# A change to a kernel

A Trainium2 kernel in raw Bass. Each change is traced through the code before it is run; then its result is given, and at the end why.

## The inputs

From the reference program:

~~~python
kernel_name = 'mk_gnn_resnorm_d4_gnn_r8_3b2ffe'
~~~

The reference program's inputs, by name, type and shape:

~~~text
x: float32 [6250, 256]
src: int32 [100000]
dst: int32 [100000]
edge_type_16: int32 [100000]
edge_type_8: int32 [100000]
L0_gnn_w1: float32 [256, 256]
L0_gnn_b1: float32 [256]
L0_gnn_g1: float32 [256]
L0_gnn_beta1: float32 [256]
L0_gnn_wr: float32 [256, 256]
L0_gnn_br: float32 [256]
L0_gnn_wroot: float32 [256, 256]
L0_gnn_w2: float32 [256, 256]
L0_gnn_b2: float32 [256]
L0_gnn_g2: float32 [256]
L0_gnn_beta2: float32 [256]
L1_gnn_W_rel: float32 [3, 8, 256, 256]
L1_gnn_W_root: float32 [3, 256, 256]
L1_gnn_bias: float32 [3, 256]
L2_gnn_relvectors: float32 [16, 256]
L2_gnn_w_ih: float32 [768, 256]
L2_gnn_w_hh: float32 [768, 256]
L2_gnn_b_ih: float32 [768]
L2_gnn_b_hh: float32 [768]
L3_gnn_W: float32 [256, 256]
L3_gnn_att_src: float32 [4, 64]
L3_gnn_att_dst: float32 [4, 64]
L3_gnn_bias: float32 [256]
L3_gnn_ln_gamma: float32 [256]
L3_gnn_ln_beta: float32 [256]
~~~

## The kernel

This version passes the check below. Parts that the changes do not touch are left out, as marked.

~~~python
from contextlib import ExitStack
import concourse.bass as bass
from concourse import mybir
F32 = mybir.dt.float32
BF16 = mybir.dt.bfloat16
I32 = mybir.dt.int32
ALU = mybir.AluOpType
ACT = mybir.ActivationFunctionType
AX = mybir.AxisListType.X
P = 128
N, D, E = 6250, 256, 100000
NT = -(-N // P)
NP = NT * P
LAST = N - (NT - 1) * P
EC = -(-E // P)
ELAST = E - (P - 1) * EC
TU = 7
TI = NT // TU
U = 16
HALF = U // 2
MAXCH = (P * EC + (NT + 1) * (P - 1)) // P
CI = -(-MAXCH // U)
NCH = CI * U
NB = NT + 1
SU = 16
SI = EC // SU
SREST = EC - SI * SU
# ... lines 28 to 31 left out
KD = D // P
# ... lines 33 to 38 left out
NPH = 8
assert NT == TU * TI and NCH == U * CI
class Link:
    def __init__(self, eng, sem):
        self.eng, self.sem, self.base, self.n = eng, sem, 0, 0
# ... lines 44 to 47 left out
    def enter(self, i, per_trip):
        self.outer, self.per_trip = self.base + self.n, per_trip
        self.base, self.n = self.outer + per_trip * i, 0
    def leave(self, trips):
        assert self.n == self.per_trip, self.n
        self.base, self.n = self.outer + self.per_trip * trips, 0
def program(nc, a, out):
    ctx = ExitStack()
    with ctx:
        def sb(name, shape, dt=F32):
            return ctx.enter_context(nc.sbuf_tensor(name, shape, dt))
        def sem(name):
            return ctx.enter_context(nc.semaphore(name))
        def dram(name, shape, dt=F32):
            return nc.dram_tensor(name, shape, dt, kind="Internal").ap()
        slots_d = dram("slots_d", [P * NCH, 4], I32)
# ... lines 64 to 67 left out
        X = sb("X", [P, NT, D])
        A = sb("A", [P, NT, W3])
        Y = sb("Y", [P, NT * D])
        Y3 = Y[:, :].rearrange("p (t d) -> p t d", d=D)
        edges = sb("edges", [P, 4, NCH], I32)
# ... lines 73 to 76 left out
        bucket_of = sb("bucket_of", [1, NCH], I32)
# ... lines 78 to 86 left out
        idx = sb("idx", [P, U], I32)
# ... lines 88 to 93 left out
        payload = gflat[:, 0:4 * EC].rearrange("p (e w) -> p e w", w=4).bitcast(I32)
        payload_f = gflat[:, 0:4 * EC].rearrange("p (e w) -> p e w", w=4)
        loaded = gflat[:, 0:4 * NCH].rearrange("p (c w) -> p c w", w=4).bitcast(I32)
        slot_row = gflat[:, 4 * EC:5 * EC].bitcast(I32)
        at0 = 5 * EC
        sc_idx = gflat[:, at0:at0 + SU].bitcast(I32)
        sc_pay = gflat[:, at0 + SU:at0 + 5 * SU].rearrange("p (u w) -> p u w", w=4).bitcast(I32)
# ... lines 101 to 104 left out
        chunk_no = aflat[:, 11 * EC:11 * EC + NCH]
        bucket_f = aflat[:, 12 * EC + 64:12 * EC + 64 + NCH]
# ... lines 107 to 112 left out
        wroot1 = Y[:, o1:o1 + L1 * KD * D].rearrange("p (l k d) -> p l k d", l=L1, k=KD)
# ... lines 114 to 143 left out
        w3 = Y[:, 0:KD * D].rearrange("p (k d) -> p k d", k=KD)
        o3 = KD * D
        att_s, att_t, bias3, gamma3, beta3 = (Y[:, o3 + k * D:o3 + (k + 1) * D] for k in range(5))
# ... lines 147 to 172 left out
        stats = sflat[:, 0:NT * 6].rearrange("p (t s) -> p t s", s=6)
        mv = sflat[:, NT * 6:NT * 8].rearrange("p (t s) -> p t s", s=2)
        mean_b, scale_b = stage[:, 0, :], stage[:, 1, :]
        out0 = oh[:, :, :].rearrange("p (s q) n -> p s (q n)", s=2)
        s_dve = sem("s_dve")
        s_pool = sem("s_pool")
        s_const = sem("s_const")
# ... lines 180 to 186 stand in the diff
        s_turn_w = sem("s_turn_w")
        s_wt = sem("s_wt")
        s_cnt = sem("s_cnt")
        s_tot = sem("s_tot")
        s_slot = sem("s_slot")
        s_blank = sem("s_blank")
        s_blank_d = sem("s_blank_d")
        s_sc = [sem(f"s_sc{k}") for k in range(2)]
# ... lines 195 to 198 left out
        s_turn = [sem(f"s_turn{k}") for k in range(NPH)]
        s_turned = [sem(f"s_turned{k}") for k in range(NPH)]
        s_prod = [sem(f"s_prod{k}") for k in range(NPH)]
        s_evac = [sem(f"s_evac{k}") for k in range(NPH)]
# ... lines 203 to 206 left out
        s_sq_used = sem("s_sq_used")
        s_h = sem("s_h")
        s_out0 = [sem(f"s_out0{k}") for k in range(2)]
        s_table = sem("s_table")
        s_var = sem("s_var")
        s_root = sem("s_root")
        s_acc0 = sem("s_acc0")
        s_x = sem("s_x")
        s_idx = [sem(f"s_idx{k}") for k in range(2)]
        s_g = [sem(f"s_g{k}") for k in range(U)]
        s_issue = sem("s_issue")
# ... lines 218 to 224 stand in the diff
        s_rel_act = sem("s_rel_act")
        s_rel_out = [sem(f"s_rel_out{k}") for k in range(2)]
        s_w2 = sem("s_w2")
        s_turn_w2 = sem("s_turn_w2")
        s_gru_w = sem("s_gru_w")
        s_rz = sem("s_rz")
# ... lines 231 to 234 left out
        s_w3 = sem("s_w3")
        s_att_row = sem("s_att_row")
        s_att_out = [sem(f"s_att_out{k}") for k in range(2)]
        s_logit = sem("s_logit")
        s_diag = sem("s_diag")
# ... lines 240 to 242 left out
        s_maxed = sem("s_maxed")
# ... lines 244 to 251 left out
        s_wr = sem("s_wr")
# ... lines 253 to 261 left out
        def all_rows(v):
            return v.rearrange("(o d) -> o d", o=1).broadcast_to([P, v.shape[0]])
        def over_tiles(v):
            return v.rearrange("p (o d) -> p o d", o=1).broadcast_to([P, NT, D])
        def tile_at(v, t, width=D):
            return v[:, bass.ds(t, 1), 0:width].rearrange("p o d -> p (o d)")
        def node_rows(table):
            return table.rearrange("(t p) d -> p t d", p=P)
        def before(j):
            return j if j == 0 else j - 1
        out_uses = [TI * ((TU + 1) // 2), TI * (TU // 2)]
        @block.sync
        def _(sp):
            sp.wait_ge(s_edge_pad, 4)
            for k, v in enumerate(edge_in):
                sp.dma_start(tmp(k, I32)[0:P - 1, :], v[0:(P - 1) * EC].rearrange("(p e) -> p e", e=EC))\
                    .then_inc(s_edge_in, 16)
                sp.dma_start(tmp(k, I32)[P - 1:P, 0:ELAST], v[(P - 1) * EC:E].rearrange("(o e) -> o e", o=1))\
                    .then_inc(s_edge_in, 16)
            for k, n in enumerate(mat0):
                sp.dma_start(nat0[:, k], a[n].rearrange("(b p) d -> p b d", p=P)).then_inc(s_w0, 16)
# ... lines 283 to 310 stand in the diff
                                 .rearrange("r p d -> p r d")).then_inc(s_wrel[layer], 16)
            load_wrel(0)
            load_wrel(1)
            for layer in range(L1):
# ... lines 315 to 328 stand in the diff
                sp.dma_start(nat2[:, k], a[n].rearrange("(b p) d -> p b d", p=P)).then_inc(s_w2, 16)
# ... lines 330 to 340 stand in the diff
                for j in range(TU):
                    sp.wait_ge(s_att_row, TU * i + j + 1)
                    sp.dma_start(att_d[bass.ds((TU * i + j) * P, P), :], att_row[:, j % 2, :])\
# ... lines 344 to 351 stand in the diff
            sp.wait_ge(s_out, 32)
        @block.gpsimd
        def _(pool):
            link = Link(pool, s_pool)
            pool.memset(tmp(0, I32), NT * P).then_inc(s_edge_pad, 1)
            for k in range(1, 4):
# ... lines 358 to 364 left out
            pool.iota(chunk_no, pattern=[[1, NCH]], base=0, channel_multiplier=0,
                      allow_small_or_imprecise_dtypes=True).then_inc(s_const, 1)
            pool.memset(ones[:, :], 1.0).then_inc(s_const, 1)
            pool.memset(X[:, NT - 1, :], 0.0).then_inc(s_x_pad, 1)
            link(pool.memset(blank, 0))
            pool.memset(blank.bitcast(F32)[:, :, 2:3], float(P)).then_inc(s_blank, 1)
            pool.wait_ge(s_slot, 1)
            pool.wait_ge(s_blank_d, 16)
            def scatter(k, s):
                pool.indirect_dma_start(
# ... lines 375 to 391 stand in the diff
            link(pool.tensor_copy(sc_pay[:, 0:SREST, :], payload[:, SU * SI:EC, :]))
            for k in range(SREST):
                scatter(k, s_scat)
            pool.wait_ge(s_scat, 16 * SREST)
            pool.dma_start(loaded, slots_d.rearrange("(p c) w -> p c w", p=P)).then_inc(s_edges, 16)
            def gathers(order, table, width, free, ahead):
                with pool.Fori(0, CI) as i:
                    for j in range(U):
                        if j % HALF == 0:
                            pool.wait_ge(s_idx[j // HALF], 16 * (CI * order + i + 1))
                        pool.wait_ge(free, ahead + U * i + j + 1)
                        pool.sem_inc(s_issue, 1)
                        pool.indirect_dma_start(
# ... lines 405 to 422 stand in the diff
        def _(act):
            def copy(o, v):
# ... lines 425 to 445 stand in the diff
            roots = [0]
            def root(v):
                roots[0] += 1
                act.wait_ge(s_var, roots[0])
                act.activation(v, v, ACT.Sqrt).then_inc(s_root, 1)
# ... lines 451 to 459 stand in the diff
            root(scale_b)
            act.wait_ge(s_h, 1)
            turn_tiles(1, lambda b, t: copy(stage[:, b, :], tile_at(Y3, t)))
            act.wait_ge(s_edges, 16)
            for w in range(4):
                act.copy(edges[:, w, :], loaded[:, :, w]).then_inc(s_planes, 1)
            act.wait_ge(s_add, U + NCH)
# ... lines 467 to 471 left out
            act.wait_ge(s_x, 1)
            for layer in range(L1):
                if layer:
                    act.wait_ge(s_add, U + NCH * (1 + layer))
                def rel_rows(i, j):
                    for q in (1, 3):
# ... lines 478 to 484 stand in the diff
                    turn_tiles(3, lambda b, t: copy(stage[:, b, :], tile_at(X, t)), rel_rows)
                else:
                    turn_tiles(3 + layer, lambda b, t: act.activation(stage[:, b, :], tile_at(A, t), ACT.Relu),
                               rel_rows)
            root(mv[:, :, 1])
            for k in range(2):
                for h in range(KD):
                    act.wait_ge(s_turn_w2, KD * k + h + 1)
                    copy(wt2[:, k, h, 0:512], ps[:, 2 * h, :])
                    copy(wt2[:, k, h, 512:G3], ps[:, 2 * h + 1, 0:G3 - 512]).then_inc(s_gru_w, 1)
            act.wait_ge(s_turn_w2, 2 * KD + 1)
            copy(relvec_t, ps[:, 4, 0:KD * R2].rearrange("p (k r) -> p k r", k=KD)).then_inc(s_gru_w, 1)
            act.wait_ge(s_turn_w2, 2 * KD + 2)
            copy(rel_gates[:, 0:512], ps[0:R2, 5, :])
# ... lines 499 to 505 stand in the diff
            with act.Fori(0, TI) as i:
                put2(i, 0)
# ... lines 508 to 515 stand in the diff
                    act.wait_ge(s_rz, TU * i + j + 1)
                    act.activation(gates, gates, ACT.Sigmoid).then_inc(s_gates, 1)
                    act.wait_ge(s_cand, TU * i + j + 1)
                    act.activation(nn, inn, ACT.Tanh).then_inc(s_tanh, 1)
            root(mv[:, :, 1])
            act.wait_ge(s_x, 3)
            turn_tiles(7, lambda b, t: copy(stage[:, b, :], tile_at(X, t)))
            with act.Fori(0, CI) as i:
                for j in range(U):
                    act.wait_ge(s_g[j], 16 * (CI * 5 + i + 1))
# ... lines 526 to 528 left out
                    ins.then_inc(s_diag, 1)
            act.wait_ge(s_shift, 1)
            act.activation(ex_l, t_l, ACT.Exp).then_inc(s_self, 1)
            with act.Fori(0, CI) as i:
# ... lines 533 to 541 left out
                        act.activation(wrow[:, j % 4, D:W3], lg[:, j % 4, 2, :], ACT.Exp).then_inc(s_ex, 1)
            root(mv[:, :, 1])
            root(mv[:, :, 1])
        @block.tensor
        def _(pe):
            pe.sem_inc(s_mm, U)
# ... lines 548 to 553 stand in the diff
                for b in range(KD):
                    for k in range(KD):
                        at = (b * KD + k) * P
                        ins = pe.transpose(ps[:, w, at:at + P], nat0[:, w, b, k * P:(k + 1) * P], ident[:, :])
                ins.then_inc(s_turn_w, 1)
# ... lines 559 to 565 stand in the diff
                    ins.then_inc(s_turn[ph], 1)
                with pe.Fori(0, TI) as i:
                    turn(i, 0)
# ... lines 569 to 575 stand in the diff
                    ins = pe.matmul(o, turned[:, b, k * P:(k + 1) * P], w[:, k, :], start=(k == 0), stop=(k == KD - 1))
# ... lines 577 to 583 stand in the diff
                pe.wait_ge(s_y, k + 1)
                pe.matmul(ps[:, 4, 0:D], ones[:, :], Y3[:, 0, :], start=True, stop=False, skip_group_check=True)
                with pe.Fori(0, (NT - 1) // 8) as i:
                    for j in range(8):
                        ins = pe.matmul(ps[:, 4, 0:D], ones[:, :], tile_at(Y3, 8 * i + j + 1), start=False,
                                        stop=(j == 7), skip_group_check=True)
                pe.drain().then_inc(s_sum, 1)
                pe.wait_ge(s_sq, NT * k + 1)
                pe.matmul(ps[:, 5, 0:D], ones[:, :], turned[:, 0, :], start=True, stop=False,
                          skip_group_check=True).then_inc(s_sq_used, 1)
                for j in range(1, TU):
                    pe.wait_ge(s_sq, NT * k + j + 1)
                    pe.matmul(ps[:, 5, 0:D], ones[:, :], turned[:, j % 2, :], start=False, stop=(j == TU - 1),
                              skip_group_check=True).then_inc(s_sq_used, 1)
                with pe.Fori(1, TI) as i:
                    for j in range(TU):
                        pe.wait_ge(s_sq, NT * k + TU * i + j + 1)
                        pe.matmul(ps[:, 5, 0:D], ones[:, :], turned[:, j % 2, :], start=False, stop=(j == TU - 1),
                                  skip_group_check=True).then_inc(s_sq_used, 1)
                pe.drain().then_inc(s_sum, 1)
            def sums(order, width):
                with pe.Fori(0, CI) as i:
                    for j in range(U):
                        c = NCH * order + U * i + j
                        pe.wait_ge(s_oh, c + 1)
                        pe.wait_ge(s_g[j], 16 * (CI * order + i + 1))
                        pe.wait_ge(s_add, U + c - BANKS + 1)
                        pe.matmul(ps[:, j % BANKS, 0:width], oh[:, j % OHS, :], g[:, j, 0:width],
                                  start=True, stop=True).then_inc(s_mm, 1)
            pe.wait_ge(s_cnt, 1)
            pe.matmul(ps[:, 5, 0:NB], upper, cnt_b, start=True, stop=True)
            pe.matmul(ps[:, 5, 64:64 + NB], ones[:, :], cnt_b, start=True, stop=True).then_inc(s_tot, 1)
            pe.wait_ge(s_wt, 4)
# ... lines 617 to 651 stand in the diff
            for w in range(2):
                for k in range(KD):
                    if w:
                        pe.wait_ge(s_gru_w, k + 1)
                    for b in range(nb2):
                        ins = pe.transpose(ps[:, 2 * k + b // 4, b % 4 * P:(b % 4 + 1) * P],
# ... lines 658 to 663 left out
            for o, lo, hi in ((ps[0:R2, 5, :], 0, 512), (ps[0:R2, 6, 0:G3 - 512], 512, G3)):
                for k in range(KD):
                    ins = pe.matmul(o, relvec_t[:, k, :], wt2[:, 0, k, lo:hi], start=(k == 0), stop=(k == KD - 1))
            ins.then_inc(s_turn_w2, 1)
            pe.wait_ge(s_gru_w, 2 * KD + 2)
            sums(4, D + R2)
# ... lines 670 to 676 stand in the diff
                                     ident[:, :])
                pe.transpose(ps[0:R2, 4 + j % 2, 0:P], cstage[:, j % 2, :], ident[:, :]).then_inc(s_turn[6], 1)
            with pe.Fori(0, TI) as i:
                turn2(i, 0)
                for j in range(TU):
# ... lines 682 to 689 stand in the diff
                        pe.matmul(rz, x_k, wt2[:, 0, k, 0:512], start=(k == 0), stop=False)
                        pe.matmul(rz, h_k, wt2[:, 1, k, 0:512], start=False, stop=False)
                    pe.matmul(rz, cturned[:, b, :], rel_gates[:, 0:512], start=False, stop=True)
                    for k in range(KD):
                        pe.matmul(inp, turned[:, b, k * P:(k + 1) * P], wt2[:, 0, k, 512:G3], start=(k == 0), stop=False)
                    pe.matmul(inp, cturned[:, b, :], rel_gates[:, 512:G3], start=False, stop=True)
                    for k in range(KD):
# ... lines 697 to 709 stand in the diff
                    pe.wait_ge(s_diag, U + c + 1)
                    pe.wait_ge(s_miss, c + 1)
                    pe.wait_ge(s_red, U + c - BANKS + 1)
                    o = ps[:, j % BANKS, :]
                    pe.matmul(o, ones[:, :], diag[:, j % 2].rearrange("p h e -> p (h e)"), start=True, stop=False)
                    pe.matmul(o, miss[:, j % OHS, :], big_ident[:, :, :].rearrange("p h e -> p (h e)"),
# ... lines 716 to 718 left out
            with pe.Fori(0, CI) as i:
                for k in range(U + 4):
# ... lines 721 to 724 left out
                    if 1 <= k <= U:
                        j = k - 1
                        t = pe.value_load(bucket_of[0:1, bass.ds(U * i + j, 1)], min_val=0, max_val=NT - 1)
# ... lines 728 to 731 left out
                    if k >= 4:
                        j = k - 4
                        pe.wait_ge(s_wr, U + U * i + j + 1)
                        pe.wait_ge(s_add3, U + U * i + j - BANKS + 1)
                        pe.matmul(ps[:, j % BANKS, 0:W3], ohb[:, j % OHB, :], wrow[:, j % 4, :], start=True, stop=True)\
                            .then_inc(s_mm3, 1)
        @block.vector
        def _(dve):
            link = Link(dve, s_dve)
            dve.sem_inc(s_add, U)
            dve.sem_inc(s_red, U)
# ... lines 743 to 748 stand in the diff
            link(dve.tensor_scalar(ident[:, :], col[:, :], prow, None, ALU.is_equal))
            for h in range(H):
                ins = dve.tensor_scalar(big_ident[:, h, :], ident[:, :], BIG, None, ALU.mult)
            ins.then_inc(s_ident, 1)
            dst_i, src_i, rel_i, typ_i, int_w = (tmp(k, I32) for k in range(5))
            bucket, node, work, rank, pos = (tmp(k) for k in range(5, 10))
# ... lines 755 to 761 left out
            link(dve.tensor_copy(payload[:, :, 0], src_i))
# ... lines 763 to 765 left out
            link(dve.scalar_tensor_tensor(payload[:, :, 1], node, float(NP), work, ALU.mult, ALU.add))
            link(dve.memset(pos, 0.0))
            with dve.Fori(0, NB) as b:
                link.enter(b, 5)
                link(dve.tensor_scalar(work, bucket, iota_b[:, bass.ds(b, 1)], None, ALU.is_equal))
                link(dve.tensor_tensor_scan(rank, work, work, 0.0, ALU.add, ALU.max))
                link(dve.tensor_scalar(cnt_b[:, bass.ds(b, 1)], rank[:, EC - 1:EC], 1.0, None, ALU.mult))
                link(dve.tensor_tensor(rank, rank, work, ALU.mult))
                link(dve.tensor_tensor(pos, pos, rank, ALU.add))
                link.leave(NB)
            dve.sem_inc(s_cnt, 1)
# ... lines 777 to 786 left out
            with dve.Fori(0, NB) as b:
                link.enter(b, 2)
                link(dve.tensor_scalar(work, bucket, iota_b[:, bass.ds(b, 1)], base_b[:, bass.ds(b, 1)],
                                       ALU.is_equal, ALU.mult))
                link(dve.tensor_tensor(pos, pos, work, ALU.add))
                link.leave(NB)
# ... lines 793 to 797 left out
            dve.scalar_tensor_tensor(slot_row, node, float(NCH), work, ALU.mult, ALU.add).then_inc(s_slot, 1)
            bf, cn = bucket_f[0:1, :], chunk_no[0:1, :]
            link(dve.memset(bf, 0.0))
            with dve.Fori(0, NT - 1) as b:
                link.enter(b, 1)
                link(dve.scalar_tensor_tensor(bf, cn, end_b[0:1, bass.ds(b, 1)], bf, ALU.is_ge, ALU.add))
                link.leave(NT - 1)
            link(dve.tensor_copy(bucket_of[0:1, :], bf))
# ... lines 806 to 814 stand in the diff
                dve.sem_inc(s_var, 1)
                dve.wait_ge(s_root, roots[0])
                link(dve.reciprocal(v, v))
            def batch_norm(k, gamma, beta):
                link(dve.tensor_scalar(Y3[:, NT - 1, :], Y3[:, NT - 1, :], pmask, None, ALU.mult))
                dve.sem_inc(s_y, 1)
                dve.wait_ge(s_sum, 2 * k + 1)
                link(dve.tensor_scalar(mean_b, ps[:, 4, 0:D], 1.0 / N, None, ALU.mult))
                link(dve.tensor_tensor(Y3, Y3, over_tiles(mean_b), ALU.subtract))
                link(dve.tensor_scalar(Y3[:, NT - 1, :], Y3[:, NT - 1, :], pmask, None, ALU.mult))
                dve.sem_inc(s_dev, 1)
                dve.wait_ge(s_sum, 2 * k + 2)
                link(dve.tensor_scalar(scale_b, ps[:, 5, 0:D], 1.0 / N, EPS, ALU.mult, ALU.add))
# ... lines 828 to 831 left out
            def layer_norm(v):
                with dve.Fori(0, TI) as i:
                    link.enter(i, 1)
# ... lines 835 to 837 left out
                    link.leave(TI)
# ... lines 839 to 848 left out
                with dve.Fori(0, TI) as i:
                    link.enter(i, 1)
                    for j in range(TU):
                        t = TU * i + j
                        ins = dve.tensor_scalar(tile_at(v, t), tile_at(v, t), mv[:, bass.ds(t, 1), 0],
                                                mv[:, bass.ds(t, 1), 1], ALU.subtract, ALU.mult)
                    link(ins)
                    link.leave(TI)
            def sums(order, with_types=False):
                def one_hot(i, j):
                    c = NCH * order + U * i + j
                    dve.wait_ge(s_mm, U + c - OHS + 1)
                    if with_types:
                        dve.tensor_scalar(g[:, j, D:D + R2], col[:, 0:R2], edges_f[:, 3, bass.ds(U * i + j, 1)],
                                          None, ALU.is_equal)
                    dve.tensor_scalar(oh[:, j % OHS, :], col[:, :], edges_f[:, 2, bass.ds(U * i + j, 1)],
                                      None, ALU.is_equal).then_inc(s_oh, 1)
                with dve.Fori(0, CI) as i:
                    one_hot(i, 0)
                    one_hot(i, 1)
                    for j in range(U):
                        if j + 2 < U:
                            one_hot(i, j + 2)
                        c = NCH * order + U * i + j
                        t = dve.value_load(bucket_of[0:1, bass.ds(U * i + j, 1)], min_val=0, max_val=NT - 1)
                        dve.wait_ge(s_mm, U + c + 1)
# ... lines 875 to 878 left out
                        dve.tensor_tensor(tile_at(A, t), tile_at(A, t), ps[:, j % BANKS, 0:D], ALU.add)\
                            .then_inc(s_add, 1)
                dve.wait_ge(s_add, U + NCH * (order + 1))
            dve.wait_ge(s_rows0, 16 * 7)
            evacuate(0, lambda i, j: dve.tensor_tensor(tile_at(Y3, TU * i + j), ps[:, j % 2, 0:D], B1, ALU.add))
            batch_norm(0, G1, BETA1)
# ... lines 885 to 895 stand in the diff
            batch_norm(1, G2, BETA2)
# ... lines 897 to 903 stand in the diff
                    for q in (0, 2):
# ... lines 905 to 919 stand in the diff
            link(dve.memset(A2, 0.0))
            link(dve.memset(counts, 0.0))
            dve.sem_inc(s_x, 1)
            sums(4, True)
            dve.wait_ge(s_w2, 80)
            link(dve.tensor_tensor(b_ih[:, 0:512], b_ih[:, 0:512], b_hh[:, 0:512], ALU.add))
            with dve.Fori(0, TI) as i:
# ... lines 927 to 937 stand in the diff
                    dve.wait_ge(s_tanh, t + 1)
                    link(dve.tensor_tensor(hn, tile_at(X, t), nn, ALU.subtract))
                    link(dve.tensor_tensor(hn, hn, gates[:, D:2 * D], ALU.mult))
                    link(dve.tensor_tensor(hn, hn, nn, ALU.add))
                    dve.tensor_tensor(tile_at(X, t), tile_at(X, t), hn, ALU.add).then_inc(s_gru, 1)
                    dve.wait_ge(s_gru, t + 1)
# ... lines 944 to 956 stand in the diff
                        link(dve.tensor_tensor(att_tmp, ps[:, b, 0:D], v, ALU.mult))
                        link(dve.tensor_reduce(tile_at(o, t, H), att_tmp.rearrange("p (h f) -> p h f", h=H),
                                               AX, ALU.add))
                    link(dve.tensor_scalar(att_row[:, b, D:W3], tile_at(src_l, t, H), 1.0, None, ALU.mult))
                    dve.sem_inc(s_att_row, 1)
                    dve.sem_inc(s_evac[7], 1)
                link.leave(TI)
            dve.sem_inc(s_logit, 1)
            link(dve.tensor_copy(max_l, src_l))
            def misses(i, j):
                dve.wait_ge(s_spread, U + U * i + j - OHS + 1)
                dve.tensor_scalar(miss[:, j % OHS, :], col[:, :], edges_f[:, 2, bass.ds(U * i + j, 1)], -1.0,
                                  ALU.is_equal, ALU.add).then_inc(s_miss, 1)
            with dve.Fori(0, CI) as i:
                misses(i, 0)
                misses(i, 1)
                for j in range(U):
                    if j + 2 < U:
                        misses(i, j + 2)
# ... lines 976 to 987 stand in the diff
            link(dve.tensor_tensor(t_l, src_l, dst_l, ALU.add))
            link(dve.scalar_tensor_tensor(t_l, t_l, 0.2, t_l, ALU.mult, ALU.max))
            link(dve.tensor_tensor(t_l, t_l, m_l, ALU.subtract))
            dve.sem_inc(s_shift, 1)
            dve.wait_ge(s_self, 1)
            link(dve.tensor_copy(A[:, :, D:W3], ex_l))
# ... lines 994 to 997 left out
            dve.sem_inc(s_acc0, 1)
            with dve.Fori(0, CI) as i:
                link.enter(i, 2 * U)
                for k in range(U + 5):
                    if k < U:
                        c = U * i + k
                        dve.wait_ge(s_mm3, U + c - OHB + 1)
                        dve.tensor_scalar(ohb[:, k % OHB, :], col[:, :], edges_f[:, 2, bass.ds(c, 1)], None,
                                          ALU.is_equal).then_inc(s_ohb, 1)
                    if 2 <= k < U + 2:
                        j, c = k - 2, U * i + k - 2
                        dve.wait_ge(s_dm, U + c + 1)
                        dve.wait_ge(s_g[j], 16 * (CI * 6 + i + 1))
# ... lines 1011 to 1015 left out
                    if 3 <= k < U + 3:
# ... lines 1017 to 1019 left out
                        dve.tensor_tensor(wrow[:, j % 4, 0:D].rearrange("p (h f) -> p h f", h=H),
                                          g[:, j, 0:D].rearrange("p (h f) -> p h f", h=H), ex, ALU.mult)\
                            .then_inc(s_wr, 1)
                    if k >= 5:
                        j, c = k - 5, U * i + k - 5
                        t = dve.value_load(bucket_of[0:1, bass.ds(c, 1)], min_val=0, max_val=NT - 1)
# ... lines 1026 to 1029 left out
                link.leave(CI)
            dve.wait_ge(s_add3, U + NCH)
# ... lines 1032 to 1035 left out
            link(dve.tensor_tensor(A2, A2, X[:, :, :], ALU.add))
# ... lines 1037 to 1039 left out
            link(dve.scalar_tensor_tensor(X[:, :, :], A2, 0.0, X[:, :, :], ALU.max, ALU.add))
            layer_norm(X)
            dve.sem_inc(s_x, 1)
_INS = ["x", "src", "dst", "edge_type_16", "edge_type_8"] + [f"L0_gnn_{n}" for n in (
    "w1", "b1", "g1", "beta1", "wr", "br", "wroot", "w2", "b2", "g2", "beta2")] + [
    "L1_gnn_W_rel", "L1_gnn_W_root", "L1_gnn_bias"] + [f"L2_gnn_{n}" for n in (
        "relvectors", "w_ih", "w_hh", "b_ih", "b_hh")] + [f"L3_gnn_{n}" for n in (
            "W", "att_src", "att_dst", "bias", "ln_gamma", "ln_beta")]
def kernel(**inputs):
# ... lines 1049 to 1057 left out
    out = nc.dram_tensor("out", (N, D), F32, kind="ExternalOutput").ap()
# ... lines 1059 to 1061 left out
~~~

## The check

Each version is built for the chip and then run in the instruction-level simulator with its race detector on. The run must end, and the outputs must be finite and agree with the reference within bounds. A version can fail by a data race, a semaphore race, a deadlock, NaN or inf, wrong values, a read of memory that it has not written, or a refusal by the build. The simulator fills memory that was never written with NaN and refuses most reads of bytes that still belong to an earlier tile.

## Change 1, to the kernel above

~~~diff
--- before.py
+++ after.py
@@ -180,7 +180,6 @@
         s_ident = sem("s_ident")
         s_edge_in = sem("s_edge_in")
         s_edge_pad = sem("s_edge_pad")
-        s_x_in = sem("s_x_in")
         s_x_pad = sem("s_x_pad")
         s_w0 = sem("s_w0")
         s_rows0 = sem("s_rows0")
@@ -218,7 +217,6 @@
         s_oh = sem("s_oh")
         s_mm = sem("s_mm")
         s_add = sem("s_add")
-        s_w1 = sem("s_w1")
         s_wrel = [sem(f"s_wrel{k}") for k in range(L1)]
         s_rel_mm = sem("s_rel_mm")
         s_rel_dve = sem("s_rel_dve")
@@ -283,28 +281,27 @@
             for k, n in enumerate(vec0):
                 sp.dma_start(rows0[:, k, :], all_rows(a[n])).then_inc(s_rows0, 16)
             sp.wait_ge(s_x_pad, 1)
-            sp.dma_start(X[:, 0:NT - 1, :], node_rows(a["x"][0:(NT - 1) * P, :])).then_inc(s_x_in, 16)
-            sp.dma_start(X[0:LAST, NT - 1, :], a["x"][(NT - 1) * P:N, :]).then_inc(s_x_in, 16)
+            sp.dma_start(X[:, 0:NT - 1, :], node_rows(a["x"][0:(NT - 1) * P, :])).then_inc(s_out0[0], 16)
+            sp.dma_start(X[0:LAST, NT - 1, :], a["x"][(NT - 1) * P:N, :]).then_inc(s_out0[1], 16)
             sp.wait_ge(s_blank, 1)
             sp.dma_start(slots_d.rearrange("(p c) w -> p c w", p=P), blank).then_inc(s_blank_d, 16)
             with sp.Fori(0, TI) as i:
                 for j in range(TU):
-                    sp.wait_ge(s_evac[1], TU * i + j + 1)
+                    sp.wait_ge(s_evac[1], 1 + TU * i + j + 1)
                     sp.dma_start(rows_d[bass.ds((TU * i + j) * P, P), :], out0[:, j % 2, :])\
                         .then_inc(s_out0[j % 2], 16)
-            def sweep_indices(order, word):
+            def sweep_indices(order, word, used, ahead):
                 with sp.Fori(0, CI) as i:
                     for h in range(2):
-                        for k in range(HALF * h, HALF * (h + 1)):
-                            sp.wait_ge(s_g[k], 16 * (CI * order + i))
+                        sp.wait_ge(used, ahead + U * i + HALF * (h + 1))
                         sp.dma_start(idx[:, HALF * h:HALF * (h + 1)],
                                      edges[:, word, bass.ds(U * i + HALF * h, HALF)]).then_inc(s_idx[h], 16)
             sp.wait_ge(s_planes, 4)
-            sweep_indices(0, 0)
+            sweep_indices(0, 0, s_mm, 0)
             sp.wait_ge(s_x, 1)
-            sp.dma_start(wroot1, a["L1_gnn_W_root"].rearrange("l (k p) d -> p l k d", p=P)).then_inc(s_w1, 16)
+            sp.dma_start(wroot1, a["L1_gnn_W_root"].rearrange("l (k p) d -> p l k d", p=P)).then_inc(s_rel_out[0], 16)
             sp.dma_start(bias1, a["L1_gnn_bias"].rearrange("(o l) d -> o l d", o=1).broadcast_to([P, L1, D]))\
-                .then_inc(s_w1, 16)
+                .then_inc(s_rel_out[1], 16)
             def load_wrel(layer):
                 for k in range(KD):
                     sp.dma_start(wrel[layer % 2][:, k], a["L1_gnn_W_rel"][layer, :, k * P:(k + 1) * P, :]
@@ -315,14 +312,14 @@
                 with sp.Fori(0, TI) as i:
                     for j in range(TU):
                         done = 2 * (NT * layer + TU * i + j + 1)
-                        sp.wait_ge(s_rel_dve, done)
-                        sp.wait_ge(s_rel_act, done)
+                        sp.wait_ge(s_rel_dve, 1 + done)
+                        sp.wait_ge(s_rel_act, 1 + done)
                         sp.dma_start(rel_d.rearrange("(r n) d -> n r d", r=R1)[bass.ds((TU * i + j) * P, P), :, :],
                                      rel_out[:, j % 2]).then_inc(s_rel_out[j % 2], 16)
                 if layer + 2 < L1:
-                    sp.wait_ge(s_prod[3 + layer], NT)
+                    sp.wait_ge(s_prod[3 + layer], 1 + NT)
                     load_wrel(layer + 2)
-                sweep_indices(1 + layer, 1)
+                sweep_indices(1 + layer, 1, s_mm, NCH * (1 + layer))
             sp.wait_ge(s_x, 2)
             sp.dma_start(node_rows(rows_d), X[:, :, :]).then_inc(s_table, 16)
             for k, n in enumerate(["L2_gnn_w_ih", "L2_gnn_w_hh"]):
@@ -330,11 +327,11 @@
             sp.dma_start(b_ih, all_rows(a["L2_gnn_b_ih"])).then_inc(s_w2, 16)
             sp.dma_start(b_hh, all_rows(a["L2_gnn_b_hh"])).then_inc(s_w2, 16)
             sp.dma_start(relvec, a["L2_gnn_relvectors"]).then_inc(s_w2, 16)
-            sweep_indices(4, 0)
+            sweep_indices(4, 0, s_mm, NCH * 4)
             sp.wait_ge(s_x, 3)
-            sp.dma_start(w3, a["L3_gnn_W"].rearrange("(k p) d -> p k d", p=P)).then_inc(s_w3, 16)
-            for v, n in ((att_s, "L3_gnn_att_src"), (att_t, "L3_gnn_att_dst")):
-                sp.dma_start(v, all_rows(a[n].rearrange("h f -> (h f)"))).then_inc(s_w3, 16)
+            sp.dma_start(w3, a["L3_gnn_W"].rearrange("(k p) d -> p k d", p=P)).then_inc(s_att_out[0], 16)
+            sp.dma_start(att_s, all_rows(a["L3_gnn_att_src"].rearrange("h f -> (h f)"))).then_inc(s_att_out[1], 16)
+            sp.dma_start(att_t, all_rows(a["L3_gnn_att_dst"].rearrange("h f -> (h f)"))).then_inc(s_w3, 16)
             for v, n in ((bias3, "L3_gnn_bias"), (gamma3, "L3_gnn_ln_gamma"), (beta3, "L3_gnn_ln_beta")):
                 sp.dma_start(v, all_rows(a[n])).then_inc(s_w3, 16)
             with sp.Fori(0, TI) as i:
@@ -344,8 +341,8 @@
                         .then_inc(s_att_out[j % 2], 16)
             sp.wait_ge(s_logit, 1)
             sp.dma_start(node_rows(src_logit_d), src_l).then_inc(s_table, 16)
-            sweep_indices(5, 0)
-            sweep_indices(6, 0)
+            sweep_indices(5, 0, s_diag, 0)
+            sweep_indices(6, 0, s_wr, 0)
             sp.wait_ge(s_x, 4)
             sp.dma_start(node_rows(out[0:(NT - 1) * P, :]), X[:, 0:NT - 1, :]).then_inc(s_out, 16)
             sp.dma_start(out[(NT - 1) * P:N, :], X[0:LAST, NT - 1, :]).then_inc(s_out, 16)
@@ -375,17 +372,20 @@
                     out=slots_d, out_offset=bass.IndirectOffsetOnAxis(ap=sc_idx[:, k:k + 1], axis=0),
                     in_=sc_pay[:, k, :], in_offset=None).then_inc(s, 16)
             half = SU // 2
-            with pool.Fori(0, SI) as i:
-                link.enter(i, 4)
+            def stage_edges(at, h):
+                link(pool.tensor_copy(sc_idx[:, half * h:half * (h + 1)], slot_row[:, bass.ds(at, half)]))
+                link(pool.tensor_copy(sc_pay[:, half * h:half * (h + 1), :], payload[:, bass.ds(at, half), :]))
+                pool.sem_inc(s_issue, 1)
+                for k in range(half * h, half * (h + 1)):
+                    scatter(k, s_sc[h])
+            stage_edges(0, 0)
+            stage_edges(half, 1)
+            with pool.Fori(1, SI) as i:
+                link.enter(i - 1, 4)
                 for h in range(2):
                     pool.wait_ge(s_sc[h], 16 * half * i)
-                    at = SU * i + half * h
-                    link(pool.tensor_copy(sc_idx[:, half * h:half * (h + 1)], slot_row[:, bass.ds(at, half)]))
-                    link(pool.tensor_copy(sc_pay[:, half * h:half * (h + 1), :], payload[:, bass.ds(at, half), :]))
-                    pool.sem_inc(s_issue, 1)
-                    for k in range(half):
-                        scatter(half * h + k, s_sc[h])
-                link.leave(SI)
+                    stage_edges(SU * i + half * h, h)
+                link.leave(SI - 1)
             for h in range(2):
                 pool.wait_ge(s_sc[h], 16 * half * SI)
             link(pool.tensor_copy(sc_idx[:, 0:SREST], slot_row[:, SU * SI:EC]))
@@ -405,18 +405,18 @@
                             out=g[:, j, 0:width], out_offset=None, in_=table,
                             in_offset=bass.IndirectOffsetOnAxis(ap=idx[:, j:j + 1], axis=0)).then_inc(s_g[j], 16)
             for b in range(2):
-                pool.wait_ge(s_out0[b], 16 * out_uses[b])
+                pool.wait_ge(s_out0[b], 16 * (1 + out_uses[b]))
             gathers(0, rows_d, D, s_mm, 0)
             for layer in range(L1):
                 for b in range(2):
-                    pool.wait_ge(s_rel_out[b], 16 * (layer + 1) * out_uses[b])
+                    pool.wait_ge(s_rel_out[b], 16 * (1 + (layer + 1) * out_uses[b]))
                 gathers(1 + layer, rel_d, D, s_mm, NCH * (1 + layer))
             pool.wait_ge(s_table, 16)
             gathers(4, rows_d, D, s_mm, NCH * 4)
             pool.wait_ge(s_table, 32)
             gathers(5, src_logit_d, H, s_diag, 0)
             for b in range(2):
-                pool.wait_ge(s_att_out[b], 16 * out_uses[b])
+                pool.wait_ge(s_att_out[b], 16 * (1 + out_uses[b]))
             pool.wait_ge(s_diag, U + NCH)
             gathers(6, att_d, W3, s_wr, 0)
         @block.scalar
@@ -425,21 +425,23 @@
                 return act.activation(o, v, ACT.Copy)
             act.sem_inc(s_diag, U)
             act.sem_inc(s_ohts, U)
+            for s in s_turned + [s_rel_act]:
+                act.sem_inc(s, 1)
             for k in range(4):
                 act.wait_ge(s_turn_w, k + 1)
                 copy(wt[:, k].rearrange("p k (b o) -> p k b o", b=KD),
                      ps[:, k, :].rearrange("p (b k o) -> p k b o", b=KD, k=KD)).then_inc(s_wt, 1)
             def turn_tiles(ph, staged, extra=None, begin=0):
                 def put(i, j):
-                    act.wait_ge(s_turn[ph], TU * i + before(j))
+                    act.wait_ge(s_turn[ph], 1 + TU * i + before(j))
                     staged(j % 2, TU * i + j).then_inc(s_stage[ph], 1)
                 with act.Fori(0, TI) as i:
                     put(i, 0)
                     for j in range(TU):
                         if j + 1 < TU:
                             put(i, j + 1)
-                        act.wait_ge(s_turn[ph], TU * i + j + 1)
-                        act.wait_ge(s_prod[ph], TU * i + before(j))
+                        act.wait_ge(s_turn[ph], 1 + TU * i + j + 1)
+                        act.wait_ge(s_prod[ph], 1 + TU * i + before(j))
                         copy(turned[:, j % 2, :], ps[:, 6 + j % 2, 0:D]).then_inc(s_turned[ph], 1)
                         if extra:
                             extra(i, j)
@@ -451,9 +453,10 @@
             def squares(k):
                 with act.Fori(0, TI) as i:
                     for j in range(TU):
-                        act.wait_ge(s_sq_used, NT * k + TU * i + before(j))
+                        act.wait_ge(s_sq_used, 1 + NT * k + TU * i + before(j))
                         act.activation(turned[:, j % 2, :], tile_at(Y3, TU * i + j), ACT.Square).then_inc(s_sq, 1)
-            act.wait_ge(s_x_in, 32)
+            for b in range(2):
+                act.wait_ge(s_out0[b], 16)
             turn_tiles(0, lambda b, t: copy(stage[:, b, :], tile_at(X, t)))
             act.wait_ge(s_dev, 1)
             squares(0)
@@ -478,7 +481,7 @@
                         act.wait_ge(s_rel_mm, 4 * (NT * layer + TU * i + j) + q + 1)
                         if q == 1:
                             act.wait_ge(s_rel_out[j % 2], 16 * (
-                                out_uses[j % 2] * layer + ((TU + 1) // 2 if j % 2 == 0 else TU // 2) * i + j // 2))
+                                1 + out_uses[j % 2] * layer + ((TU + 1) // 2 if j % 2 == 0 else TU // 2) * i + j // 2))
                         copy(rel_out[:, j % 2, 2 * q:2 * q + 2, :].rearrange("p r d -> p (r d)"), ps[:, q, :])\
                             .then_inc(s_rel_act, 1)
                 if layer == 0:
@@ -499,7 +502,7 @@
             copy(rel_gates[:, 512:G3], ps[0:R2, 6, 0:G3 - 512]).then_inc(s_gru_w, 1)
             act.wait_ge(s_add, U + NCH * 5)
             def put2(i, j):
-                act.wait_ge(s_turn[6], TU * i + before(j))
+                act.wait_ge(s_turn[6], 1 + TU * i + before(j))
                 copy(stage[:, j % 2, :], tile_at(A, TU * i + j))
                 copy(cstage[:, j % 2, :], tile_at(counts, TU * i + j, R2))
                 copy(stage2[:, j % 2, :], tile_at(X, TU * i + j)).then_inc(s_stage[6], 1)
@@ -508,8 +511,8 @@
                 for j in range(TU):
                     if j + 1 < TU:
                         put2(i, j + 1)
-                    act.wait_ge(s_turn[6], TU * i + j + 1)
-                    act.wait_ge(s_prod[6], TU * i + before(j))
+                    act.wait_ge(s_turn[6], 1 + TU * i + j + 1)
+                    act.wait_ge(s_prod[6], 1 + TU * i + before(j))
                     copy(turned[:, j % 2, :], ps[:, 6 + j % 2, 0:D])
                     copy(turned2[:, j % 2, :], ps[:, 6 + j % 2, D:2 * D])
                     copy(cturned[:, j % 2, :], ps[0:R2, 4 + j % 2, 0:P]).then_inc(s_turned[6], 1)
@@ -548,6 +551,8 @@
             pe.sem_inc(s_spread, U)
             pe.sem_inc(s_dm, U)
             pe.sem_inc(s_mm3, U)
+            for s in s_turn + s_prod + [s_sq_used]:
+                pe.sem_inc(s, 1)
             pe.wait_ge(s_ident, 1)
             pe.wait_ge(s_w0, 64)
             for w in range(4):
@@ -559,7 +564,7 @@
             def turn_tiles(ph, products):
                 def turn(i, j):
                     pe.wait_ge(s_stage[ph], TU * i + j + 1)
-                    pe.wait_ge(s_turned[ph], TU * i + before(j))
+                    pe.wait_ge(s_turned[ph], 1 + TU * i + before(j))
                     for k in range(KD):
                         ins = pe.transpose(ps[:, 6 + j % 2, k * P:(k + 1) * P], stage[:, j % 2, k * P:(k + 1) * P],
                                            ident[:, :])
@@ -569,7 +574,7 @@
                     for j in range(TU):
                         if j + 1 < TU:
                             turn(i, j + 1)
-                        pe.wait_ge(s_turned[ph], TU * i + j + 1)
+                        pe.wait_ge(s_turned[ph], 1 + TU * i + j + 1)
                         products(i, j)
             def product(o, b, w):
                 for k in range(KD):
@@ -577,7 +582,7 @@
                 return ins
             def one_product(ph, w):
                 def products(i, j):
-                    pe.wait_ge(s_evac[ph], TU * i + before(j))
+                    pe.wait_ge(s_evac[ph], 1 + TU * i + before(j))
                     product(ps[:, j % 2, 0:D], j % 2, wt[:, w]).then_inc(s_prod[ph], 1)
                 turn_tiles(ph, products)
             def sum_nodes(k):
@@ -617,35 +622,35 @@
             one_product(0, 0)
             sum_nodes(0)
             def two_products(i, j):
-                pe.wait_ge(s_evac[1], TU * i + before(j))
+                pe.wait_ge(s_evac[1], 1 + TU * i + before(j))
                 product(ps[:, j % 2, 0:D], j % 2, wt[:, 1])
                 product(ps[:, 2 + j % 2, 0:D], j % 2, wt[:, 2]).then_inc(s_prod[1], 1)
             turn_tiles(1, two_products)
-            pe.wait_ge(s_evac[1], NT)
+            pe.wait_ge(s_evac[1], 1 + NT)
             sums(0, D)
             pe.wait_ge(s_add, U + NCH)
             one_product(2, 3)
             sum_nodes(1)
-            pe.wait_ge(s_w1, 32)
+            pe.wait_ge(s_rel_out[0], 16)
             for layer in range(L1):
                 w = wrel[layer % 2].rearrange("p k r d -> p k (r d)")
                 def rel_products(i, j):
                     t = NT * layer + TU * i + j
                     for q in range(4):
                         if q % 2:
-                            pe.wait_ge(s_rel_act, 2 * t)
+                            pe.wait_ge(s_rel_act, 1 + 2 * t)
                         else:
-                            pe.wait_ge(s_rel_dve, 2 * t)
+                            pe.wait_ge(s_rel_dve, 1 + 2 * t)
                         for k in range(KD):
                             ins = pe.matmul(ps[:, q, :], turned[:, j % 2, k * P:(k + 1) * P],
                                             w[:, k, q * 512:(q + 1) * 512], start=(k == 0), stop=(k == KD - 1))
                         ins.then_inc(s_rel_mm, 1)
-                    pe.wait_ge(s_evac[3 + layer], TU * i + j)
+                    pe.wait_ge(s_evac[3 + layer], 1 + TU * i + j)
                     product(ps[:, 4, 0:D], j % 2, wroot1[:, layer]).then_inc(s_prod[3 + layer], 1)
                 pe.wait_ge(s_wrel[layer], 32)
                 turn_tiles(3 + layer, rel_products)
-                pe.wait_ge(s_rel_act, 2 * NT * (layer + 1))
-                pe.wait_ge(s_rel_dve, 2 * NT * (layer + 1))
+                pe.wait_ge(s_rel_act, 1 + 2 * NT * (layer + 1))
+                pe.wait_ge(s_rel_dve, 1 + 2 * NT * (layer + 1))
                 sums(1 + layer, D)
                 pe.wait_ge(s_add, U + NCH * (2 + layer))
             pe.wait_ge(s_w2, 80)
@@ -670,7 +675,7 @@
             pe.wait_ge(s_add, U + NCH * 5)
             def turn2(i, j):
                 pe.wait_ge(s_stage[6], TU * i + j + 1)
-                pe.wait_ge(s_turned[6], TU * i + before(j))
+                pe.wait_ge(s_turned[6], 1 + TU * i + before(j))
                 for v, at in ((stage, 0), (stage2, D)):
                     for k in range(KD):
                         pe.transpose(ps[:, 6 + j % 2, at + k * P:at + (k + 1) * P], v[:, j % 2, k * P:(k + 1) * P],
@@ -682,8 +687,8 @@
                     if j + 1 < TU:
                         turn2(i, j + 1)
                     b = j % 2
-                    pe.wait_ge(s_turned[6], TU * i + j + 1)
-                    pe.wait_ge(s_evac[6], TU * i + before(j))
+                    pe.wait_ge(s_turned[6], 1 + TU * i + j + 1)
+                    pe.wait_ge(s_evac[6], 1 + TU * i + before(j))
                     rz, inp, hid = ps[:, b, :], ps[:, 2 + b, 0:D], ps[:, 2 + b, D:2 * D]
                     for k in range(KD):
                         x_k, h_k = turned[:, b, k * P:(k + 1) * P], turned2[:, b, k * P:(k + 1) * P]
@@ -697,13 +702,13 @@
                         ins = pe.matmul(hid, turned2[:, b, k * P:(k + 1) * P], wt2[:, 1, k, 512:G3],
                                         start=(k == 0), stop=(k == KD - 1))
                     ins.then_inc(s_prod[6], 1)
-            pe.wait_ge(s_w3, 96)
+            pe.wait_ge(s_att_out[0], 16)
             pe.wait_ge(s_gru, NT)
             def att_products(i, j):
-                pe.wait_ge(s_evac[7], TU * i + before(j))
+                pe.wait_ge(s_evac[7], 1 + TU * i + before(j))
                 product(ps[:, j % 2, 0:D], j % 2, w3).then_inc(s_prod[7], 1)
             turn_tiles(7, att_products)
-            pe.wait_ge(s_evac[7], NT)
+            pe.wait_ge(s_evac[7], 1 + NT)
             with pe.Fori(0, CI) as i:
                 for j in range(U):
                     c = U * i + j
@@ -743,6 +748,8 @@
             dve.sem_inc(s_e, U)
             dve.sem_inc(s_wr, U)
             dve.sem_inc(s_add3, U)
+            for s in s_evac + [s_rel_dve, s_maxed]:
+                dve.sem_inc(s, 1)
             dve.wait_ge(s_const, 5)
             dve.tensor_scalar(upper, col[:, :], prow, None, ALU.is_gt)
             dve.tensor_scalar(pmask, prow, float(LAST), None, ALU.is_lt)
@@ -806,9 +813,9 @@
             def evacuate(ph, take):
                 with dve.Fori(0, TI) as i:
                     for j in range(TU):
-                        dve.wait_ge(s_prod[ph], TU * i + j + 1)
+                        dve.wait_ge(s_prod[ph], 1 + TU * i + j + 1)
                         take(i, j).then_inc(s_evac[ph], 1)
-                dve.wait_ge(s_evac[ph], NT)
+                dve.wait_ge(s_evac[ph], 1 + NT)
             roots = [0]
             def root(v):
                 roots[0] += 1
@@ -885,11 +892,11 @@
             dve.sem_inc(s_h, 1)
             def take1(i, j):
                 dve.tensor_tensor(tile_at(A, TU * i + j), ps[:, 2 + j % 2, 0:D], BR, ALU.add)
-                dve.wait_ge(s_out0[j % 2], 16 * (((TU + 1) // 2 if j % 2 == 0 else TU // 2) * i + j // 2))
+                dve.wait_ge(s_out0[j % 2], 16 * (1 + ((TU + 1) // 2 if j % 2 == 0 else TU // 2) * i + j // 2))
                 return dve.tensor_copy(out0[:, j % 2, :], ps[:, j % 2, 0:D])
             evacuate(1, take1)
             for b in range(2):
-                dve.wait_ge(s_out0[b], 16 * out_uses[b])
+                dve.wait_ge(s_out0[b], 16 * (1 + out_uses[b]))
             dve.wait_ge(s_planes, 4)
             sums(0)
             evacuate(2, lambda i, j: dve.tensor_tensor(tile_at(Y3, TU * i + j), ps[:, j % 2, 0:D], B2, ALU.add))
@@ -897,7 +904,7 @@
             link(dve.scalar_tensor_tensor(X[:, :, :], X[:, :, :], 2.0, Y3, ALU.mult, ALU.add))
             layer_norm(X)
             dve.sem_inc(s_x, 1)
-            dve.wait_ge(s_w1, 32)
+            dve.wait_ge(s_rel_out[1], 16)
             for layer in range(L1):
                 def take_rel(i, j):
                     t = NT * layer + TU * i + j
@@ -905,15 +912,15 @@
                         dve.wait_ge(s_rel_mm, 4 * t + q + 1)
                         if q == 0:
                             dve.wait_ge(s_rel_out[j % 2], 16 * (
-                                out_uses[j % 2] * layer + ((TU + 1) // 2 if j % 2 == 0 else TU // 2) * i + j // 2))
+                                1 + out_uses[j % 2] * layer + ((TU + 1) // 2 if j % 2 == 0 else TU // 2) * i + j // 2))
                         dve.tensor_copy(rel_out[:, j % 2, 2 * q:2 * q + 2, :].rearrange("p r d -> p (r d)"),
                                         ps[:, q, :]).then_inc(s_rel_dve, 1)
-                    dve.wait_ge(s_prod[3 + layer], TU * i + j + 1)
+                    dve.wait_ge(s_prod[3 + layer], 1 + TU * i + j + 1)
                     return dve.tensor_tensor(tile_at(A, TU * i + j), ps[:, 4, 0:D], bias1[:, layer, :], ALU.add)
                 with dve.Fori(0, TI) as i:
                     for j in range(TU):
                         take_rel(i, j).then_inc(s_evac[3 + layer], 1)
-                dve.wait_ge(s_evac[3 + layer], NT)
+                dve.wait_ge(s_evac[3 + layer], 1 + NT)
                 sums(1 + layer)
             link(dve.scalar_tensor_tensor(X[:, :, :], A2, 0.0, X[:, :, :], ALU.max, ALU.add))
             layer_norm(X)
@@ -927,11 +934,11 @@
                 link.enter(i, 4 * TU)
                 for j in range(TU):
                     t, b = TU * i + j, j % 2
-                    dve.wait_ge(s_prod[6], t + 1)
+                    dve.wait_ge(s_prod[6], 1 + t + 1)
                     dve.tensor_tensor(gates, ps[:, b, :], b_ih[:, 0:512], ALU.add).then_inc(s_rz, 1)
                     dve.tensor_tensor(hn, ps[:, 2 + b, D:2 * D], b_hh[:, 512:G3], ALU.add)
                     dve.tensor_tensor(inn, ps[:, 2 + b, 0:D], b_ih[:, 512:G3], ALU.add).then_inc(s_evac[6], 1)
-                    dve.wait_ge(s_evac[6], t + 1)
+                    dve.wait_ge(s_evac[6], 1 + t + 1)
                     dve.wait_ge(s_gates, t + 1)
                     link(dve.tensor_tensor(hn, hn, gates[:, 0:D], ALU.mult))
                     dve.tensor_tensor(inn, inn, hn, ALU.add).then_inc(s_cand, 1)
@@ -944,13 +951,14 @@
                 link.leave(TI)
             layer_norm(X)
             dve.sem_inc(s_x, 1)
-            dve.wait_ge(s_w3, 96)
+            dve.wait_ge(s_w3, 64)
+            dve.wait_ge(s_att_out[1], 16)
             with dve.Fori(0, TI) as i:
                 link.enter(i, 5 * TU)
                 for j in range(TU):
                     t, b = TU * i + j, j % 2
-                    dve.wait_ge(s_prod[7], t + 1)
-                    dve.wait_ge(s_att_out[b], 16 * (((TU + 1) // 2 if b == 0 else TU // 2) * i + j // 2))
+                    dve.wait_ge(s_prod[7], 1 + t + 1)
+                    dve.wait_ge(s_att_out[b], 16 * (1 + ((TU + 1) // 2 if b == 0 else TU // 2) * i + j // 2))
                     dve.tensor_scalar(tile_at(A, t), ps[:, b, 0:D], 1.0, None, ALU.mult)
                     dve.tensor_copy(att_row[:, b, 0:D], ps[:, b, 0:D])
                     for v, o in ((att_t, dst_max), (att_s, src_l)):
@@ -976,12 +984,12 @@
                     c = U * i + j
                     t = dve.value_load(bucket_of[0:1, bass.ds(c, 1)], min_val=0, max_val=NT - 1)
                     dve.wait_ge(s_spread, U + c + 1)
-                    dve.wait_ge(s_maxed, c)
+                    dve.wait_ge(s_maxed, 1 + c)
                     dve.tensor_reduce(red, ps[:, j % BANKS, :].rearrange("p (h e) -> p h e", h=H), AX, ALU.max)\
                         .then_inc(s_red, 1)
                     dve.wait_ge(s_red, U + c + 1)
                     dve.tensor_tensor(tile_at(max_l, t, H), tile_at(max_l, t, H), red, ALU.max).then_inc(s_maxed, 1)
-            dve.wait_ge(s_maxed, NCH)
+            dve.wait_ge(s_maxed, 1 + NCH)
             dst_l, m_l = dst_max[:, :, 0:H], dst_max[:, :, H:2 * H]
             link(dve.tensor_tensor(max_l, max_l, dst_l, ALU.add))
             link(dve.scalar_tensor_tensor(m_l, max_l, 0.2, max_l, ALU.mult, ALU.max))
~~~

### Trace

1. Hunks in order.
   - `s_x_in` and `s_w1` are removed.
   - The X loads now increment `s_out0[0]` and `s_out0[1]`.
   - The `rows_d` store wait on `s_evac[1]` gains 1.
   - `sweep_indices` drops its `s_g[k]` waits for one wait on `used`, which is `s_mm`, `s_diag` or `s_wr`. It writes `idx` and increments `s_idx[h]`.
   - `wroot1` and `bias1` increment `s_rel_out[0]` and `s_rel_out[1]`. `w3` and `att_s` increment `s_att_out[0]` and `s_att_out[1]`. `s_w3` keeps four loads.
   - The scatter loop is peeled once (`sc_idx`, `sc_pay`, `s_sc`).
   - The Activation queue adds 1 to `s_turned` and `s_rel_act`. The tensor queue adds 1 to `s_turn`, `s_prod` and `s_sq_used`. The vector queue adds 1 to `s_evac`, `s_rel_dve` and `s_maxed`. Their waits gain 1.

2. X loads. Activation waits for both `s_out0[b]` at 16. Could a `rows_d` store supply that 16 instead? Such a store needs `s_evac[1]`, which follows phase 0 on all engines, so it cannot come first. `take1` at i=0, j=0 waits for 16*(1+0)=16, which the X load supplies. At i=0, j=2 it waits for 32, which is the load plus the store of j=0. At i=6, j=6 on b=0 it waits for 16*(1+4*6+3)=448, which is 27 earlier stores plus the load. The pool waits for 16*(1+28) on b=0 and 16*(1+21) on b=1. These counts close.

3. Offsets of 1. The adder of each initial 1 is the engine that later increments that semaphore.
   - `s_turned` is waited at `1 + TU * i + before(j)` in `turn` and `turn2`, and at `1 + TU * i + j + 1` before the products.
   - `s_prod` is waited in `turn_tiles`, phase 6, `evacuate`, `take_rel`, the phase 6 and 7 vector loops, and the sync wait `1 + NT`. All are shifted.
   - `s_evac` is shifted in `one_product`, `two_products`, `rel_products`, phase 6, `att_products`, the closing waits and sync.
   - `s_rel_dve` and `s_rel_act` in layer 0, tile 0 wait for 1, and at the layer's end for 1+98. Sync waits for `1 + done`. All are shifted.
   - `s_maxed` waits for `1 + c` and then `1 + NCH`; chunk c has c increments plus 1.
   No printed wait on these names stayed unshifted.

4. Constants. `wroot1` is read by the tensor queue after `pe.wait_ge(s_rel_out[0], 16)`. `bias1` is read by the vector queue after its `s_rel_out[1]` wait. The first `rel_d` store needs products that come after the tensor wait, and the second needs vector copies that come after the vector wait, so neither can satisfy these waits early. `s_w3` receives `att_t`, `bias3`, `gamma3` and `beta3`: 4*16=64, matching the new wait. `att_s` is covered by `s_att_out[1]` at 16, and `w3` by `s_att_out[0]` at 16. This place is sound.

5. Scatter peel. EC=782 and SU=16, so SI=48. The peeled calls stage 0..7 and 8..15. Trip i=1 waits for `s_sc[h]` at 128, exactly the eight peeled scatters of that half. Trip 47 waits for 128*47. `link.enter(i - 1, 4)` at i=1 has base offset 0, each trip holds two links per half, and `leave(SI - 1)` matches 47 trips. The body of `Link.__call__` is left out; the counts printed are consistent.

6. Index sweep, order 0. `s_mm` starts at U=16.
   - i=0, h=0 needs 8 and h=1 needs 16, both free at once with `idx` unused.
   - i=1, h=0 needs 24, so eight matmuls are done, and each had waited for its `s_g[j]`. The gathers that read `idx[:, 0:8]` are complete. h=1 needs 32, so 16 are done.
   - Order 1, i=0, h=0 needs NCH+8, so NCH-8 matmuls are done. That covers chunks NCH-16..NCH-9, the last users of half 0. h=1 covers all NCH.
   - Orders 2 to 4 repeat this with `NCH * order`.
   The refill is ordered there.

7. Order 4 to order 5 changes semaphore: `sweep_indices(5, 0, s_diag, 0)`. i=0 needs 8, already met by `act.sem_inc(s_diag, U)`. Is `idx` still in use by order 4? Before it stands `sp.wait_ge(s_logit, 1)`. The vector queue gives that after `sums(4, True)`, which ends at `s_add` U+NCH*5, so every order 4 matmul and gather is done. Closed by that line.

8. Order 5 to order 6: `sweep_indices(6, 0, s_wr, 0)` follows directly, with no wait between. Is `idx` free? The last waits of sweep 5, at i=CI-1, are `s_diag` at NCH-16+8 and then NCH. With the initial 16, the second proves only NCH-16 diagonals done. The final sixteen order 5 gathers, chunks NCH-16..NCH-1, are not proven finished, and they need the very `idx` halves loaded by these two DMAs.
   Sweep 6, i=0, h=0 then waits for `s_wr` at 8. `dve.sem_inc(s_wr, U)` put 16 there at the start, so the wait passes. h=1 needs 16 and passes also. Both halves of `idx` are overwritten at once with chunks 0..15.

9. Does anything else hold it? `pool.wait_ge(s_diag, U + NCH)` is on the pool queue before the order 6 gathers; it does not hold the sync queue. The removed lines waited for every `s_g[k]` at 16*(CI*6), which proved all order 5 gathers complete. The gathers read `idx[:, j:j + 1]` while the refill writes the same bytes. The load of the last trip and the refill are also two unordered writes to one half: the Trainium skill's DMA page says two DMAs on one engine or queue are not ordered, and only the full completion semaphore gives order.

10. A second effect is that both loads add to `s_idx[0]`. The pool's wait for 16*CI*6 could be filled partly by the refill's increments, the shared-semaphore hazard that the same page describes. The refill's bytes are in conflict from its issue, while its increments land only on completion, so the memory conflict is likely met first.

11. Weighing. Everything up to the end of sweep 5 appears ordered. The 5 to 6 handover has no order on any schedule: sync cannot learn of the last sixteen gathers. The forecast is a data race on `idx`, with a semaphore race on `s_idx` as the less likely first report. Stale or wrong indices would come only after that.

Verdict before the run: it fails with a data race (chance of passing: 4 in 100).

### Result

The version failed with a data race.

~~~text
RaceCondition: Single-core race (core 0)
WRITE(idx) without proper synchronization with prior op READ(idx) that updates s_g0 to 4992, but this WRITE only waited on s_g0 >= 4976. The current op is SDMA packets on HWDGE queue of SP (qSPDynamicHW) engines 0,1,2,3,4,5,6,7,8,9,10,11,12,13,14,15 (#912 on engine 0).
Prior Instruction I-1718 :  PL DMACopy out=[dt.float32@g_set:[[4352, 128], [1, 4]]] in=[dt.float32@src_logit_d_set:[[4, 6272], [1, 4]], dt.int32@idx_set:[[16, 128], [1, 1]], R[Pool_last_index_1716]] queue=qPoolDynamic mode=Copy oob_is_err=True cce_op=AluOpType.bypass single_packet=False ant_dge_precooked=False  update:S[s_g0]+=16
Current Instruction I-806 :  SP DMACopy out=[dt.int32@idx_set:[[16, 128], [1, 8]]] in=[dt.int32@edges_set:R[SP_tmp_804][[3328, 128], [1, 8]]] queue=qSPDynamicHW mode=Copy oob_is_err=True cce_op=AluOpType.bypass single_packet=False ant_dge_precooked=False  update:S[s_idx0]+=16
~~~

## Trying a fix

Step 8 found it. `s_g0` 4992 is 16*312, the last order 5 gather. The write's 4976 is 16*311, all that `s_diag >= NCH` proves past the initial 16. The repair needs `U + NCH` on the sync queue between the sweeps; `s_logit` already covers sweep 4 to 5.

~~~diff
--- before.py
+++ after.py
@@ -343,4 +343,5 @@
             sp.dma_start(node_rows(src_logit_d), src_l).then_inc(s_table, 16)
             sweep_indices(5, 0, s_diag, 0)
+            sp.wait_ge(s_diag, U + NCH)
             sweep_indices(6, 0, s_wr, 0)
             sp.wait_ge(s_x, 4)
~~~

`s_diag` at `U + NCH` needs all order 5 diagonals, each issued after its `s_g[j]` wait, so both halves of `idx` are free and the pool's last order 5 `s_idx` waits are past. Activation reaches that count without order 6 indices, so no deadlock follows. Later trips use `s_wr`, which follows the vector queue's `s_g[j]` wait. The remaining risk is a left-out wait on a shifted semaphore in the attention part, or another hidden fault there; it looks small. Chance of passing: 88 in 100.

The patched version passed the check.

The run confirms that the added wait cures the race and that no other fault stops the check; the patched version was not run on a chip. The wait orders slightly more than needed: half 0 of `idx` would be free at `s_diag` 840, but its refill now also waits for the last eight diagonals. The rest of the change stays. The forecast's "all order 5 diagonals" rests in part on the left-out lines between Activation's `s_g[j]` wait and `ins.then_inc(s_diag, 1)`.

## Why change 1 failed

The rule that decides the case: a count on a semaphore with an initial credit proves only the count minus the credit in completions, and the first waits of a sweep on another pre-credited semaphore prove nothing about the sweep before it. It follows from `act.sem_inc(s_diag, U)` and `dve.sem_inc(s_wr, U)`. Before the change, `sp.wait_ge(s_g[k], 16 * (CI * order))` at trip 0 waited for the previous sweep's gathers themselves.

A chip would be exposed as well. The code has no wait there, and by the Trainium skill's DMA page only the full completion count shows that a DMA's data has landed; here sync has not learned that count for the last sixteen order 5 gathers, directly or through an engine that waited for it. Gathers could fetch rows for the wrong chunk (not run).

The trace in hindsight. The forecast was right, and step 8 decided it.

The result confirms the unordered read and write of `idx` in steps 8 and 9. The shared `s_idx` count of step 10 and the two unordered loads of step 9 were not reported, but follow from the code. The patched version has neither, since its wait implies that every order 5 gather, and so every sweep 5 load, is complete. Step 5 rested partly on the left-out `Link` body. Step 8 took one `s_diag` increment per chunk, with part of that loop left out; the message's count agrees.

To carry over. When waits on the consumer's own completion are replaced by a count on a pre-incremented semaphore, check each place where one sweep hands over to a sweep on a different semaphore: the initial credit can free the buffer again while the previous sweep's last users are unproven.
